# A change to a kernel

A Trainium2 kernel in raw Bass. Each change is traced through the code before it is run; then its result is given, and at the end why.

## The kernel

This version passes the check below. Parts that the changes do not touch are left out, as marked.

~~~python
from contextlib import ExitStack
import concourse.bass as bass
from concourse import mybir
ALU = mybir.AluOpType
ACT = mybir.ActivationFunctionType
AX = mybir.AxisListType
F32 = mybir.dt.float32
BF16 = mybir.dt.bfloat16
F32R = mybir.dt.float32r
I32 = mybir.dt.int32
U32 = mybir.dt.uint32
LN_EPS = 1e-5
# ... lines 13 to 20 left out
def fusion_program(nc, x, txt, ln1_g, ln1_b, w_patch, b_patch, ln2_g, ln2_b, cls_token, pos_emb,
                   w_attn, w_proj, gate_w, w1, b1, w2, b2, out):
    B, C, HH, _ = x.shape
    S, E = txt.shape[1:]
    PS = 16
    G = HH // PS
    T = 1 + G * G + S
    R = B * G
    PD = C * PS * PS
    PC = PD // 128
# ... lines 31 to 51 left out
    HALF = B // 2
    TILES = G
    WP = G // 2
    PROJ, LOGITS = EC * T, 2 * EC * T
    RANKS = EC * T
    TELLS = RANKS + (SECOND + 1) * X
# ... lines 58 to 64 stand in the diff
            return ctx.enter_context(nc.sbuf_tensor(name, shape, dt))
        def sem(name):
            return ctx.enter_context(nc.semaphore(name))
        experts = sb("experts", [128, X, FC * E])
        w2_sb = experts[:, :, :].rearrange("p e (c d) -> p e c d", c=FC)
        w1_ring = sb("w1_ring", [128, RING, EC * F])
        w1_now = w1_ring[:, :, :].rearrange("p s (k f) -> p s k f", k=EC)
        rows_room = sb("rows_room", [128, B * E])
        rows = rows_room[0:T, 0:B * E].rearrange("p (b n) -> p b n", b=B)
# ... lines 74 to 83 left out
        px = carve(C * PS * HH).rearrange("p (c n) -> p c n", c=C)[0:R]
        pxT = carve(PC * G * R).rearrange("p (c u a v r) -> p c u a v r", c=PC, u=WP, a=2, v=2)
        w_patch_sb = carve(PC * E).rearrange("p (c e) -> p c e", c=PC)
        w_nat = carve(4 * EC * E).rearrange("p (n e) -> p n e", n=4 * EC)
        b1_nat = carve(128)[0:X * FC]
        pz = carve(TILES * E).rearrange("p (s n) -> p s n", s=TILES)[0:R]
        b_patch_bc = carve(E)[0:R]
        ln2_g_bc = carve(E)[0:R]
        ln2_b_bc = carve(E)[0:R]
        pos_bc = carve(WP * E).rearrange("p (w n) -> p w n", w=WP)[0:R]
        carve = carver(w1_ring[:, :, :].rearrange("p s n -> p (s n)"))
        cls_pos = carve(2 * E).rearrange("p (s n) -> p s n", s=2)[0:1]
        ln_rows = carve(PD // 2)[0:4]
        pxn = carve(4 * PD).rearrange("p (s n) -> p s n", s=4)[0:R]
# ... lines 98 to 134 left out
        before = sb("before", [T, T], BF16)
# ... lines 136 to 141 left out
        pg = sb("pg", [128, C, 2, PC // C])
        px_six = sb("px_six", [R, G, C, 6])
        pz_six = sb("pz_six", [R, G, 6])
        pmv = sb("pmv", [R, G, 2])
        prs = sb("prs", [R, G, 2])
        zmv = sb("zmv", [R, G, 2])
        zrs = sb("zrs", [R, G, 2])
# ... lines 149 to 198 left out
        bank = [ctx.enter_context(nc.psum_tensor(f"bank{i}", [128, 512], F32)) for i in range(8)]
# ... lines 200 to 203 left out
        pg_ready = sem("pg_ready")
        ld_z = sem("ld_z")
        ld_const = sem("ld_const")
        ld_nat = sem("ld_nat")
        ld_cls = sem("ld_cls")
        ld_txt = sem("ld_txt")
# ... lines 210 to 216 stand in the diff
        st_out = [sem("st_out0"), sem("st_out1")]
        pool_const = sem("pool_const")
        pool_chain = sem("pool_chain")
        cls_done = sem("cls_done")
        v_zero = sem("v_zero")
        v_ones = sem("v_ones")
# ... lines 223 to 227 left out
        px_Tcopied = sem("px_Tcopied")
# ... lines 229 to 232 left out
        pz_biased = sem("pz_biased")
        pz_scaled = sem("pz_scaled")
        pz_done = sem("pz_done")
# ... lines 236 to 247 left out
        xnT_ps = sem("xnT_ps")
        xnT_copied = sem("xnT_copied")
# ... lines 250 to 298 left out
        act_split = sem("act_split")
        gelu_done = sem("gelu_done")
        y_ps = sem("y_ps")
        y_biased = sem("y_biased")
        blk_done = sem("blk_done")
        LN1_EARLY, PEELED = 3, 4
# ... lines 305 to 311 stand in the diff
                step(s, s % 2)
            with eng.Fori(2, B // 2 - 1) as i:
                step(2 * i, 0)
# ... lines 315 to 320 stand in the diff
            return n if not isinstance(n, int) or 0 <= n < B else None
        def early(index, least):
            return isinstance(index, int) and index < least
        block = ctx.enter_context(nc.Block())
        @block.sync
        def _(sp):
            xv = x.rearrange("b c (h p) w -> c b h (p w)", p=PS)
            for c in range(C):
                sp.dma_start(px[:, c, :], xv[c]).then_inc(ld_x[c], 16)
# ... lines 330 to 340 stand in the diff
            sp.dma_start(w_nat[:, 3 * EC:, :], w_proj.rearrange("(m p) e -> p m e", p=128)).then_inc(ld_nat, 16)
            sp.dma_start(cls_pos[:, 0, :], cls_token[0]).then_inc(ld_cls, 16)
            sp.dma_start(cls_pos[:, 1, :], pos_emb[0, 0:1, :]).then_inc(ld_cls, 16)
# ... lines 344 to 368 stand in the diff
            for e in range(X):
                sp.dma_start(w2_sb[:, e], w2[e].rearrange("(c p) d -> p c d", p=128)).then_inc(ld_w2[e], 16)
            def keep(b, par):
                sp.wait_ge(x2n_ready, b + 1)
                sp.dma_start(token_rows[bass.ds(b * T, T), :], x2[:, par, :]).then_inc(st_x2[par], 16)
            def load_w1(k):
                e = sp.value_load(blk_ex[0:1, k:k + 1], min_val=0, max_val=X - 1)
                if k >= RING:
                    sp.wait_ge(hid_ps, 2 * (k - RING + 1))
                sp.dma_start(w1_now[:, k % RING], w1[bass.ds(e, 1)].rearrange("e (k p) f -> p (e k) f", p=128))\
                    .then_inc(ld_w1[k % RING], 16)
            loop_by(2, sp, B - 2, keep)
            sp.wait_ge(blk_ex_done, 1)
# ... lines 382 to 385 left out
            sp.wait_ge(ld_blk[1], 16)
            sp.wait_ge(pv_ps, B)
            load_w1(2)
            sp.wait_ge(proj_ps, B)
            sp.dma_start(b2_bc, b2.partition_broadcast(128)).then_inc(ld_b2, 16)
            load_w1(3)
            sp.wait_ge(blk_ex_done, 2)
# ... lines 393 to 395 left out
        def _(pool):
# ... lines 397 to 435 left out
            def rstd(mv, rs, chain, base):
                n, m, _ = mv.shape
                pool.tensor_tensor(rs[:, :, 1], mv[:, :, 1], eps[0:n, 0:m], ALU.add).then_inc(chain, 1)
# ... lines 439 to 443 left out
            def tile_rstd(t):
                pool.wait_ge(pz_stats, t + 1)
                rstd(zmv[:, t:t + 1, :], zrs[:, t:t + 1, :], pz_pool, t).then_inc(pz_rstd, 1)
            def add_ln2_b(u):
                pool.tensor_tensor(pos_bc[:, u, :], pos_bc[:, u, :], ln2_b_bc, ALU.add).then_inc(posb_done, 1)
            for w in range(G):
                patch_rstd(w)
            pool.wait_ge(v_zero, 2)
            for v in range(2):
                ins = pool.memset(ones_pair[:, v, v * DK:(v + 1) * DK], 1.0)
# ... lines 454 to 464 stand in the diff
                pool.wait_ge(ln1_stats, n + 1)
                rstd(mv1[:, g, :], rs1[:, g, :], ln1_pool, 2 * n).then_inc(ln1_pool, 1)
                pool.wait_ge(ln1_pool, 2 * n + 2)
            def normalise(n, par):
                pool.tensor_tensor(xn[:, par, :], rows[:, n, :],
                                   mv1[:, n, 0:1].to_broadcast([T, E]), ALU.subtract).then_inc(xn_scaled, 1)
                pool.wait_ge(xn_scaled, n - 1)
                pool.tensor_tensor(xn[:, par, :], xn[:, par, :],
                                   rs1[:, n, 0:1].to_broadcast([T, E]), ALU.mult).then_inc(xn_ready, 1)
            ln1_rstd(0)
# ... lines 475 to 481 stand in the diff
                if k >= RING:
                    pool.wait_ge(blk_done, k - RING + 1)
                known = B if k >= EARLY else FIRST
                pool.indirect_dma_start(
                    out=blk_in[:, k % RING, :], out_offset=None, in_=token_rows[0:known * T, :],
# ... lines 487 to 491 left out
                    out=out_rows, out_offset=bass.IndirectOffsetOnAxis(ap=to_row[:, k:k + 1].bitcast(U32), axis=0),
                    in_=blk_out[:, k % 2, :], in_offset=None,
                    bounds_check=last_row, oob_is_err=False).then_inc(st_out[k % 2], 16)
            def attention(s, par):
                ahead, b = entry(s + 2), entry(s - 1)
# ... lines 497 to 502 stand in the diff
                    for image in range(2):
                        pool.wait_ge(st_x2[image], 16 * ((FIRST + 1 - image) // 2))
                    pool.wait_ge(from_row_done, 1)
                    load_block(0)
                    load_block(1)
# ... lines 508 to 528 left out
        def _(act):
            for n, vec in enumerate((ln1_g, ln1_b)):
                act.dma_start(ln_rows[2 * n:2 * n + 2, :], vec.rearrange("(u n) -> u n", u=PC // C)).then_inc(ld_ln, 16)
# ... lines 532 to 534 left out
            for u in range(PC // C):
                act.dma_start(w_patch_sb.rearrange("k (c u) e -> k u c e", c=C)[:, u],
                              w_patch.rearrange("(u k c) e -> u k c e", u=PC // C, c=C)[u]).then_inc(ld_patch, 16)
            act.wait_ge(pg_ready, 1)
            def patch_evict(w):
                first = patch_bank(w)
# ... lines 541 to 547 stand in the diff
            for w in range(G - 1):
                patch_evict(w)
            def keep_wT(g):
                act.wait_ge(wT_ps, g + 1)
                dst = w_attnT[:, :, g * 256:(g + 1) * 256] if g < 3 else w_projT[:, :, :]
                act.activation(dst, bank[6 + g % 2][:, :].rearrange("p (k n) -> p k n", k=EC), ACT.Copy)\
# ... lines 554 to 557 left out
            act.activation(b1T[:, :], bank[6][:, 0:X * FC], ACT.Copy).then_inc(wT_copied, 1)
            act.wait_ge(v_ones, 1)
            act.wait_ge(pairs_known, 1)
            A, V, OX = bank[0], bank[1], bank[7]
            def copy_xnT(n, par):
                act.wait_ge(xnT_ps, n + 1)
                if not early(n, 2):
                    act.wait_ge(v_ps, n - 1)
                act.activation(xnT[:, par, :, :], V[:, E:E + EC * T].rearrange("p (k t) -> p k t", k=EC),
                               ACT.Copy).then_inc(xnT_copied, 1)
            def copy_q(n):
                act.wait_ge(qk_ps, n + 1)
                if not early(n, 1):
# ... lines 571 to 576 left out
            def copy_v(n, par, more=True):
# ... lines 578 to 580 left out
                if not early(n, 2):
                    act.wait_ge(pv_ps, n - 1)
                act.activation(v_pad[:, par, :, 0:4:3, :],
                               V[0:T, 0:E].rearrange("p (g v d) -> p g v d", g=H // 2, v=2), ACT.Copy)\
                   .then_inc(v_copied, 1)
            copy_xnT(0, 0)
# ... lines 587 to 594 stand in the diff
                    act.wait_ge(logit_ps, r)
                act.activation(x2T[:, :, :], OX[:, 0:EC * T].rearrange("p (k t) -> p k t", k=EC),
                               ACT.Copy).then_inc(x2T_copied, 1)
            def keep_ranks():
                act.wait_ge(early_ranks_ps, 1)
                act.activation(count1[:, :], A[0:T, FIRST * X:(FIRST + 1) * X], ACT.Copy).then_inc(ranks_kept, 1)
# ... lines 601 to 605 left out
            def attention(s, par):
                f, n, m, r = entry(s), entry(s + 1), entry(s + 2), entry(s - 2)
                def copy_pT(g, copied=pT_copied):
                    act.wait_ge(pT_ps, NG * f + g + 1)
                    if g == 0 and not early(f, 1):
                        act.wait_ge(pv_ps, f)
                    act.activation(probsT[:, g, :, :, :],
                                   bank[2 + g][0:T, 0:HG * T].rearrange("p (c v t) -> p c v t", c=EC, v=2),
# ... lines 614 to 638 left out
                if m is not None:
                    copy_xnT(m, par)
# ... lines 641 to 648 left out
            def expert(k, par, split=True):
                e = act.value_load(blk_ex[0:1, bass.ds(k, 1)], min_val=0, max_val=X - 1)
                for c in range(FC):
                    if c % 4 == 0:
                        act.wait_ge(hid_ps, 2 * k + c // 4 + 1)
                        if not early(k, 2):
                            act.wait_ge(y_ps, k - 1)
                    ins = act.activation(actT[:, par, c, :],
                                         bank[2 * par + c // 4][:, c % 4 * 128:(c % 4 + 1) * 128],
# ... lines 658 to 678 left out
        def _(pe):
            pe.wait_ge(pool_const, 7)
            def keep_awake(times):
                for n in range(times):
                    pe.matmul(bank[6][0:T, 0:HG * T], ident_bf[:, :], mask_bf[:, :, :].rearrange("p h t -> p (h t)"),
                              start=True, stop=True)
            def patch_T(w):
                first = patch_bank(w)
                pe.wait_ge(px_norm, w + 1)
                if 2 <= w < G - 1:
                    pe.wait_ge(px_Tcopied, w - 1)
                for c in range(PC):
                    ins = pe.transpose(bank[first + c // 3][:, (c % 3) * R:(c % 3 + 1) * R],
                                       pxn[:, w % 4, c * 128:(c + 1) * 128], ident[0:R, 0:R])
                ins.then_inc(px_T, 1)
            def patch_mm(t, passes=range(PC)):
                a, u = t // WP, t % WP
# ... lines 696 to 705 stand in the diff
                    ins.then_inc(pz_ps, 1)
            def weight_T(g):
                if g == 0:
                    pe.wait_ge(ld_nat, 32)
                if g >= 2:
                    pe.wait_ge(wT_copied, g - 1)
                for k in range(EC):
                    for i in range(2):
                        ins = pe.transpose(bank[6 + g % 2][:, k * 256 + i * 128:k * 256 + (i + 1) * 128],
# ... lines 715 to 717 left out
            for c in range(C):
                ins = pe.transpose(bank[7][:, 4 * c:4 * c + 4], ln_rows.rearrange("r (k c) -> r c k", c=C)[:, c, :],
# ... lines 720 to 729 left out
            patch_mm(0, range(0, PC // 2))
            patch_T(3)
            patch_mm(0, range(PC // 2, PC))
# ... lines 733 to 735 left out
            patch_mm(1)
            patch_mm(2)
            weight_T(0)
            patch_mm(3)
            weight_T(1)
            patch_mm(4)
            weight_T(2)
            weight_T(3)
# ... lines 744 to 750 stand in the diff
                pe.wait_ge(xn_ready, n + 1)
                for k in range(EC):
                    ins = pe.transpose(V[:, E + k * T:E + (k + 1) * T], xn[:, par, k * 128:(k + 1) * 128],
                                       ident[0:T, 0:T])
                ins.then_inc(xnT_ps, 1)
            def project_qk(n, par):
                pe.wait_ge(xnT_copied, n + 1)
                for m in range(2 * EC):
                    for k in range(EC):
                        ins = pe.matmul(A[:, m * T:(m + 1) * T], w_attnT[:, k, m * 128:(m + 1) * 128],
                                        xnT[:, par, k, :], start=(k == 0), stop=(k == EC - 1))
                ins.then_inc(qk_ps, 1)
            def project_v(n, par):
                for k in range(EC):
                    ins = pe.matmul(V[0:T, 0:E], xnT[:, par, k, :], w_attnT[:, k, 2 * E:3 * E],
                                    start=(k == 0), stop=(k == EC - 1))
                ins.then_inc(v_ps, 1)
            def mask(g):
                pe.matmul(bank[2 + g][0:T, 0:HG * T], ident_bf[:, :],
# ... lines 770 to 795 left out
                                       ident[0:T, 0:T])
                ins.then_inc(x2T_ps, 1)
            def find_logits(r):
                pe.wait_ge(x2T_copied, r + 1)
                for k in range(EC):
                    ins = pe.matmul(OX[0:T, LOGITS:LOGITS + X], x2T[:, k, :], gate_sb[:, k, :],
# ... lines 802 to 814 stand in the diff
                def probs_T(g):
                    pe.wait_ge(exp_done, NG * f + g + 1)
                    for i in range(HG):
                        ins = pe.transpose(bank[2 + g][0:T, i * T:(i + 1) * T], probs[:, g, i, :], ident[0:T, 0:T])
                    ins.then_inc(pT_ps, 1)
                def probs_copied(g):
# ... lines 821 to 827 left out
                if f is not None:
                    pe.wait_ge(q_copied, f + 1)
                    pe.wait_ge(k_copied, 2 * f + 2)
                    for c in range(EC):
                        for j in range(PAIRS):
                            rows_j = slice(32 * j, 32 * j + 32)
                            ins = pe.matmul(bank[2 + j][0:T, c * 2 * T:(c + 1) * 2 * T], q_sb[rows_j, c, :],
                                            k_pair[rows_j, c, :, :].rearrange("p v t -> p (v t)"),
# ... lines 836 to 841 stand in the diff
                    normed_T(r, par)
                if isinstance(s, int) and s == FIRST + 2:
                    early_ranks()
                if n is not None:
                    project_qk(n, 1 - par)
                if b is not None:
                    pe.wait_ge(o_done, b + 1)
                    for k in range(EC):
                        ins = pe.matmul(O[0:T, PROJ:PROJ + E], oT[:, k, :], w_projT[:, k, :],
                                        start=(k == 0), stop=(k == EC - 1))
                    ins.then_inc(proj_ps, 1)
                if r is not None:
# ... lines 854 to 859 stand in the diff
                    pe.wait_ge(xnT_copied, n + 1)
                    project_v(n, 1 - par)
                if m is not None:
# ... lines 863 to 868 stand in the diff
                        for g in range(NG - 1):
                            next_mask(g)
                    probs_copied(2)
                    probs_copied(3)
                    if b is not None:
                        pe.wait_ge(resid_done, b + 1)
# ... lines 875 to 879 left out
                        pe.wait_ge(tokens_tagged, 1)
                        tell(V[:, 0:2 * EARLY], tagged1, FIRST, 0, 2).then_inc(tokens_ps, 1)
                    for v in range(2):
                        for j in range(PAIRS):
                            out = OX[32 * j:32 * j + 32, EC * T:2 * EC * T]
# ... lines 885 to 890 stand in the diff
                                out = O[32 * j:32 * j + 32, c * T:(c + 1) * T]
                                ins = pe.matmul(out, v_pad[:, par, PAIRS * c + j, 2 * v:2 * v + 2, :]
                                                .rearrange("p u d -> p (u d)"), probsT[:, j, c, v, :],
                                                start=(c == 0 and v == 0), stop=(v == 1), skip_group_check=True)
                    ins.then_inc(pv_ps, 1)
# ... lines 896 to 898 left out
            def block_T(k, slot):
                pe.wait_ge(ld_blk[slot], 16 // RING * (k - slot) + 16)
                if early(k, 1):
# ... lines 902 to 904 left out
                for c in range(EC):
                    ins = pe.transpose(bank[6][:, c * 128:(c + 1) * 128],
                                       blk_in[:, slot, c * 128:(c + 1) * 128], ident[:, :])
                ins.then_inc(blkT_ps, 1)
            def hidden(k, slot, halves=range(FC // 4)):
# ... lines 910 to 912 left out
                for n in halves:
                    if not early(k, 2):
                        pe.wait_ge(gelu_done, 2 * (k - 2) + n + 1)
                    for j in range(4):
                        f = 4 * n + j
                        for c in range(EC):
                            ins = pe.matmul(bank[2 * par + n][:, j * 128:(j + 1) * 128],
# ... lines 920 to 922 left out
            def down(k, par):
                pe.wait_ge(act_split, k - EARLY + 1)
                pe.wait_ge(y_biased, k - 1)
                for c in range(FC):
                    if c % (FC // 2) == 0:
                        pe.wait_ge(w2_split, 2 * (k - EARLY) + c // (FC // 2) + 1)
                    for n, (a, w) in enumerate(((act_up, w2_up), (act_up, w2_low), (act_low, w2_up))):
                        ins = pe.matmul(bank[4 + par][:, 0:E], a[:, c, :], w[:, c, :],
# ... lines 931 to 934 left out
            def down_whole(k, par, e, half):
                if half == 0 and not early(k, 2):
                    pe.wait_ge(y_biased, k - 1)
                pe.wait_ge(gelu_done, 2 * k + half + 1)
                for c in range(half * FC // 2, (half + 1) * FC // 2):
                    ins = pe.matmul(bank[4 + par][:, 0:E], actT[:, par, c, :], w2_sb[:, bass.ds(e, 1), c, :],
                                    start=(c == 0), stop=(c == FC - 1))
                if half:
# ... lines 943 to 955 left out
            tell(bank[5][:, 0:PIECES * EARLY], tagged1, FIRST, 2, 2 + PIECES).then_inc(weights_ps, 1)
# ... lines 957 to 997 left out
        def _(dve):
            patches = px.rearrange("r c (p w q) -> r c w p q", p=PS, w=G)
# ... lines 1000 to 1012 left out
                                  patches[:, :, w], pmv[:, w, 0:1], prs[:, w, 0:1],
                                  ALU.subtract, ALU.mult).then_inc(px_norm, 1)
            def last_evict():
                w = G - 1
                first = patch_bank(w)
                dve.wait_ge(px_T, w + 1)
                for c in range(PC):
                    src = bank[first + c // 3][:, (c % 3) * R:(c % 3 + 1) * R]
                    ins = dve.tensor_scalar(pxT[:, c, w // 2, :, w % 2, :], src.rearrange("p (a r) -> p a r", a=2),
                                            pg[:, c // 2, 0, c % 2:c % 2 + 1], pg[:, c // 2, 1, c % 2:c % 2 + 1],
                                            ALU.mult, ALU.add)
                ins.then_inc(last_Tcopied, 1)
# ... lines 1025 to 1031 stand in the diff
                dve.bn_aggr(zmv[:, t, :], pz_six[:, t, :]).then_inc(pz_stats, 1)
                dve.wait_ge(pz_stats, t + 1)
                dve.scalar_tensor_tensor(out=z, in0=z, scalar=zmv[:, t, 0:1], in1=ln2_g_bc,
                                         op0=ALU.subtract, op1=ALU.mult).then_inc(pz_scaled, 1)
            def tile_rows(t):
                z = pz[:, t, :]
                if t < WP:
                    dve.wait_ge(posb_done, t + 1)
                dve.wait_ge(pz_scaled, t + 1)
                dve.wait_ge(pz_rstd, t + 1)
                dve.scalar_tensor_tensor(out=z, in0=z, scalar=zrs[:, t, 0:1], in1=pos_bc[:, t % WP, :],
                                         op0=ALU.mult, op1=ALU.add).then_inc(pz_done, 1)
            dve.wait_ge(pool_const, 8)
            dve.tensor_reduce(in_pair[:, :], head_of[:, :].rearrange("p (j v) -> p v j", v=2), AX.X, ALU.add)\
               .then_inc(pairs_known, 1)
            dve.wait_ge(pg_ps, 1)
            dve.tensor_copy(pg[:, :, :, :].rearrange("p c n u -> p (c n u)"), bank[7][:, 0:4 * C]).then_inc(pg_ready, 1)
            patch_stats(0)
            patch_stats(1)
            for w in range(G - 2):
                patch_norm(w)
# ... lines 1053 to 1068 stand in the diff
                    dve.wait_ge(ld_rows[1], ROW_LOADS)
                for b in entries:
                    ins = dve.bn_stats(six1[:, b, :], rows[:, b, :])
                ins.then_inc(ln1_chain, 1)
                dve.wait_ge(ln1_chain, n + 1)
                for b in entries:
                    ins = dve.bn_aggr(mv1[:, b, :], six1[:, b, :])
                ins.then_inc(ln1_stats, 1)
            dve.wait_ge(ld_txt, 32)
            dve.wait_ge(ld_rows[0], ROW_LOADS)
            def ln1_norm(b):
                dve.wait_ge(ln1_pool, 2 * b + 2)
                dve.tensor_scalar(xn[:, b, :], rows[:, b, :], mv1[:, b, 0:1], rs1[:, b, 0:1],
                                  ALU.subtract, ALU.mult).then_inc(xn_ready, 1)
            ln1_statistics(0)
            ln1_statistics(1)
# ... lines 1085 to 1094 stand in the diff
                steps[0] += 1
            def linked():
                dve.wait_ge(r_chain, steps[0])
            def then(*results):
                for ins in results:
                    link(ins)
# ... lines 1101 to 1104 left out
            def shift_logits(first, last):
                shape = [T, last - first, X]
                over_x = lmax[:, first:last].unsqueeze(2).to_broadcast(shape)
# ... lines 1108 to 1111 left out
            def number_largest(first, last):
                key = lkey[:, first:last, :]
                linked()
                link(dve.scalar_tensor_tensor(out=key, in0=key, scalar=float(-X),
                                              in1=expert_no[:, :].unsqueeze(1).to_broadcast([T, last - first, X]),
                                              op0=ALU.mult, op1=ALU.add))
# ... lines 1118 to 1120 left out
            def choose(first, last):
                over_x = lfirst[:, first:last].unsqueeze(2).to_broadcast([T, last - first, X])
# ... lines 1123 to 1128 left out
            def compare_counts():
                dve.wait_ge(ranks_kept, 1)
                link(dve.tensor_tensor(many[:, :, 0:FULLS], count1[:, :].unsqueeze(2).to_broadcast([T, X, FULLS]),
                                       filled[:, 1:FULLS + 1].unsqueeze(1).to_broadcast([T, X, FULLS]), ALU.is_ge))
            def sum_full():
                linked()
                link(dve.tensor_reduce(nfull[:, :], many[:, :, 0:FULLS], AX.X, ALU.add))
            def end_full():
                linked()
                link(dve.tensor_tensor_scan(early_end[:, 1:], ones_f[:, :], nfull[:, :], 0.0, ALU.mult, ALU.add))
# ... lines 1139 to 1141 left out
            def compare_blocks(n, ends):
                linked()
                link(dve.tensor_tensor(blk_cmp[:, 0:n, :], blk_no[0:1, 0:n].unsqueeze(2).to_broadcast([1, n, X]),
                                       ends.unsqueeze(1).to_broadcast([1, n, X]), ALU.is_ge))
            def count_ends(n):
                linked()
                link(dve.tensor_reduce(blk_ex_f[:, 0:n], blk_cmp[:, 0:n, :], AX.X, ALU.add))
# ... lines 1149 to 1152 left out
            def early_slots():
                dve.wait_ge(ranks_kept, 2)
                link(dve.scalar_tensor_tensor(out=slot_of[:, 0:FIRST, :],
                                              in0=early_end[:, 0:X].unsqueeze(1).to_broadcast([T, FIRST, X]),
                                              scalar=float(SLOT), in1=ranks[:, 0:FIRST, :],
                                              op0=ALU.mult, op1=ALU.add))
            def find_left_over():
                linked()
                link(dve.scalar_tensor_tensor(out=left_over[:, :, :],
                                              in0=early_end[:, 1:].unsqueeze(1).to_broadcast([T, FIRST, X]),
                                              scalar=float(SLOT), in1=slot_of[:, 0:FIRST, :],
                                              op0=ALU.mult, op1=ALU.is_le))
            def push_left_over():
                linked()
                link(dve.scalar_tensor_tensor(out=slot_of[:, 0:FIRST, :], in0=left_over[:, :, :], scalar=float(AWAY),
                                              in1=slot_of[:, 0:FIRST, :], op0=ALU.mult, op1=ALU.add))
# ... lines 1169 to 1171 left out
            def sum_slots(n):
                linked()
                link(dve.tensor_reduce(pos_f[:, 0:n], slot_of[:, 0:n, :], AX.X, ALU.add))
# ... lines 1175 to 1185 left out
            def find_blocks(into, n, first, blocks):
                linked()
                link(dve.tensor_tensor(into[:, :, :], slot_f[:, 1, 0:n].unsqueeze(2).to_broadcast([T, n, blocks]),
                                       blk_no[:, first:first + blocks].unsqueeze(1).to_broadcast([T, n, blocks]),
                                       ALU.is_equal))
            def find_slots(first, last):
                shape = [T, last - first, SLOT]
                dve.tensor_tensor(in_slot[:, first:last, :], slot_f[:, 0, first:last].unsqueeze(2).to_broadcast(shape),
                                  slot_no[:, :].unsqueeze(1).to_broadcast(shape), ALU.is_equal)\
                   .then_inc(in_slot_done, 1)
            def tag(into, blocks, first, last):
                shape = [T, into.shape[1], last - first, into.shape[3]]
                linked()
                return dve.tensor_tensor(into[:, :, first:last, :], blocks[:, :, :].unsqueeze(2).to_broadcast(shape),
                                         tags[:, 0:into.shape[1], first:last].unsqueeze(3).to_broadcast(shape),
                                         ALU.mult)
            def read_tokens(bank_part, first, n):
                link(dve.tensor_copy(token_of[:, first:first + n], bank_part[:, 0:n]))
                linked()
                link(dve.scalar_tensor_tensor(out=token_of[:, first:first + n], in0=token_of[:, first:first + n],
                                              scalar=float(T), in1=bank_part[:, n:2 * n],
                                              op0=ALU.mult, op1=ALU.add))
                linked()
                dve.tensor_scalar(from_row[:, first:first + n], token_of[:, first:first + n], float(-T), 0.0,
                                  ALU.add, ALU.max).then_inc(from_row_done, 1)
            def sum_exps(part):
                link(dve.tensor_reduce(lsum[:, part], lexp[:, part, :], AX.X, ALU.add))
# ... lines 1213 to 1220 left out
            def read_weights(bank_part, first, n):
                return dve.tensor_reduce(slot_weight[:, first:first + n],
                                         bank_part.rearrange("p (n k) -> p k n", n=PIECES), AX.X, ALU.add)
            dve.wait_ge(pool_const, 14)
            A, V, O, OX = bank[0], bank[1], bank[6], bank[7]
# ... lines 1226 to 1229 left out
            def ln2_norm(b, par):
                dve.wait_ge(ln2_rstd, b + 1)
                if not early(b, 2):
# ... lines 1233 to 1235 left out
            def attention(s, par):
# ... lines 1237 to 1240 left out
                def largest(g):
                    dve.wait_ge(scores_ps, NG * f + g + 1)
                    dve.tensor_reduce(smax[:, g, :], bank[2 + g][0:T, 0:HG * T].rearrange("p (h t) -> p h t", h=HG),
                                      AX.X, ALU.max).then_inc(max_done, 1)
                def subtract_largest(g):
                    dve.wait_ge(max_done, NG * f + g + 1)
                    if g == 0 and not early(f, 1):
                        dve.wait_ge(pT_ps, NG * f)
                    dve.tensor_tensor(probs[:, g, :, :],
                                      bank[2 + g][0:T, 0:HG * T].rearrange("p (h t) -> p h t", h=HG),
                                      smax[:, g, :].unsqueeze(2).to_broadcast([T, HG, T]),
# ... lines 1252 to 1261 left out
                if b is not None:
                    dve.wait_ge(pv_ps, b + 1)
                    dve.wait_ge(rsum_done, b + 1)
                    if not early(b, 1):
# ... lines 1266 to 1268 left out
                if f is not None:
# ... lines 1270 to 1280 left out
                        end_full()
                    largest(3)
                    if routing:
                        cap_full()
                    subtract_largest(2)
                    if routing:
# ... lines 1287 to 1292 stand in the diff
                        keep_experts(0, EARLY)
                if isinstance(s, int) and s + LN1_EARLY < len(LN1_GROUPS):
                    ln1_statistics(s + LN1_EARLY)
                if choosing:
                    keep_logits(r)
                if ending:
# ... lines 1299 to 1301 left out
                if b is not None:
                    res = x2[:, 1 - par, RES:RES + E]
                    dve.wait_ge(proj_ps, b + 1)
                    if not early(b, 2):
                        dve.wait_ge(st_x2[1 - par], 8 * (b - (1 - par)))
                    dve.tensor_tensor(res, O[0:T, PROJ:PROJ + E], rows[:, b, :], ALU.add).then_inc(resid_done, 1)
# ... lines 1308 to 1320 left out
                        weight_piece(first_part, 1)
                    dve.wait_ge(ln2_chain, b + 1)
                if f is not None and not routing:
                    dve.wait_ge(pT_ps, NG * f + 3)
                    if not early(f, 1):
                        dve.wait_ge(pv_ps, f)
# ... lines 1327 to 1332 stand in the diff
                    dve.bn_aggr(mv2[:, 1 - par, :], six2[:, 1 - par, :]).then_inc(ln2_stats, 1)
                if choosing:
                    number_largest(0, FIRST)
                    first_largest(0, FIRST)
                    choose(0, FIRST)
                if routing:
# ... lines 1339 to 1352 left out
            def copy_block(k, par):
                dve.wait_ge(blkT_ps, k + 1)
                if not early(k, 2):
                    dve.wait_ge(hid_ps, 2 * (k - 1))
                dve.tensor_copy(blkT[:, par, :, :], bank[6][:, 0:E].rearrange("p (c t) -> p c t", c=EC))\
# ... lines 1358 to 1370 left out
            def lower_w2(k, half, e):
                part = slice(half * FC // 2, (half + 1) * FC // 2)
                dve.wait_ge(w2_upper, 2 * (k - EARLY) + half + 1)
                dve.tensor_tensor(w2_low[:, part, :], w2_sb[:, bass.ds(e, 1), part, :],
                                  w2_up[:, part, :].bitcast(F32), ALU.subtract).then_inc(w2_split, 1)
            def finish_block(k, slot, e):
# ... lines 1377 to 1379 left out
                if not early(k, 2):
                    dve.wait_ge(st_out[par], 8 * (k - par))
                dve.tensor_tensor(y, bank[4 + par][:, 0:E], b2_bc[:, e, :], ALU.add).then_inc(y_biased, 1)
                dve.wait_ge(y_biased, k + 1)
                dve.wait_ge(ld_blk[slot], 16 // RING * (k - slot) + 16)
                dve.scalar_tensor_tensor(out=y, in0=y, scalar=slot_weight[:, bass.ds(k, 1)],
                                         in1=blk_in[:, slot, RES:RES + E], op0=ALU.mult, op1=ALU.add)\
                   .then_inc(blk_done, 1)
            def turn(base, off, slot, known):
                k = base + off
                split_act(k, slot % 2)
                for half in range(2):
                    lower_w2(k, half, expert_of((base, off), known))
# ... lines 1393 to 1398 left out
            dve.tensor_scalar(to_row[:, 0:EARLY], token_of[:, 0:EARLY], float(-T), None, ALU.add)\
# ... lines 1400 to 1403 left out
            read_weights(bank[5][:, 0:PIECES * EARLY], 0, EARLY).then_inc(early_weights, 1)
# ... lines 1405 to 1413 left out
            then(dve.tensor_tensor(count[:, :], count1[:, :], late[:, SECOND, :], ALU.add),
                 dve.tensor_tensor(ranks[:, FIRST:, :], late[:, 0:SECOND, :],
                                   count1[:, :].unsqueeze(1).to_broadcast([T, SECOND, X]), ALU.add))
            then(dve.tensor_tensor(many[:, :, :], count[:, :].unsqueeze(2).to_broadcast([T, X, NFULL]),
                                   filled[:, :].unsqueeze(1).to_broadcast([T, X, NFULL]), ALU.is_gt))
            then(dve.tensor_reduce(nblk[:, :], many[:, :, :], AX.X, ALU.add))
            then(dve.tensor_tensor_scan(blk_end[:, :], ones_f[:, :], nblk[:, :], 0.0, ALU.mult, ALU.add))
            then(dve.tensor_tensor(late_end[:, :], blk_end[:, :], early_end[:, 1:], ALU.subtract))
            link(dve.scalar_tensor_tensor(out=start[:, :], in0=late_end[:, :], scalar=float(EARLY), in1=nblk[:, :],
                                          op0=ALU.add, op1=ALU.subtract))
            compare_blocks(LATE, late_end[0:1, :])
            link(dve.scalar_tensor_tensor(out=slot_of[:, :, :], in0=start[:, :].unsqueeze(1).to_broadcast([T, B, X]),
                                          scalar=float(SLOT), in1=ranks[:, :, :], op0=ALU.mult, op1=ALU.add))
# ... lines 1427 to 1431 left out
            link(dve.tensor_tensor(pos_f[:, 0:FIRST], pos_f[:, 0:FIRST], away[:, :], ALU.add))
# ... lines 1433 to 1457 left out
            then(dve.tensor_tensor(vacant[:, late_blocks], vacant[:, late_blocks], token_of[:, late_blocks], ALU.add))
            dve.tensor_scalar(to_row[:, late_blocks], vacant[:, late_blocks], float(-T), None, ALU.add)\
# ... lines 1460 to 1473 left out
            for half in range(2):
                lower_w2(k, half, expert_of((0, k), last))
# ... lines 1476 to 1481 left out
def kernel(**inputs):
# ... lines 1483 to 1488 left out
    for name in _INS:
        a = _np.ascontiguousarray(inputs[name])
        arrays[f"in_{name}_dram"] = a
        args.append(nc.dram_tensor(f"in_{name}_dram", a.shape, _mybir.dt.from_np(a.dtype),
# ... lines 1493 to 1496 left out
    args.append(nc.dram_tensor("out_0_dram", shape, _mybir.dt.float32, kind="ExternalOutput").ap())
# ... lines 1498 to 1500 left out
~~~

## The check

Each version is built for the chip and then run in the instruction-level simulator with its race detector on. The run must end, and the outputs must be finite and agree with the reference within bounds. A version can fail by a data race, a semaphore race, a deadlock, NaN or inf, wrong values, a read of memory that it has not written, or a refusal by the build. The simulator fills memory that was never written with NaN and refuses most reads of bytes that still belong to an earlier tile.

## Change 1, to the kernel above

~~~diff
--- before.py
+++ after.py
@@ -58,7 +58,6 @@
     assert EARLY == RING and LATE >= (B * T - EARLY * SLOT + X * (SLOT - 1)) // SLOT
     assert EARLY + LATE <= AWAY // SLOT and FIRST + 1 >= B - 2
     token_rows = nc.dram_tensor("token_rows", [B * T, 2 * E], F32)
-    patch_rows = nc.dram_tensor("patch_rows", [G, R, E], F32)
     out_rows = out.rearrange("b t d -> (b t) d")
     with ExitStack() as ctx:
         def sb(name, shape, dt=F32):
@@ -210,7 +209,6 @@
         ld_rows = [sem("ld_rows0"), sem("ld_rows1")]
         ld_w2 = [sem(f"ld_w2_{e}") for e in range(X)]
         ld_w1 = [sem(f"ld_w1_{s}") for s in range(RING)]
-        st_patch = [sem("st_patch0"), sem("st_patch1")]
         st_x2 = [sem("st_x2_0"), sem("st_x2_1")]
         ld_blk = [sem(f"ld_blk{s}") for s in range(RING)]
         ld_b2 = sem("ld_b2")
@@ -305,7 +303,7 @@
         later = -(-(B - 4) // PEELED)
         LN1_GROUPS = [range(0, 1), range(1, 2), range(2, 4)] + [range(n, min(n + later, B)) for n in range(4, B, later)]
         PATCH_LOADS = 16 * (PC // C)
-        Z_LOADS = 16 * 5
+        Z_LOADS = 16 * (3 + 2 * WP)
         ROW_LOADS = 16 * 2 * WP
         def attention_steps(eng, step):
             for s in range(PEELED):
@@ -315,6 +313,8 @@
                 step(2 * i + 1, 1)
             for s in range(B - 2, B + 1):
                 step(s, s % 2)
+        def product_bank(t):
+            return 6 if t == TILES - 1 else 4 + t % 2
         def patch_bank(w):
             return 6 if w == G - 1 else 2 * (w % 2)
         def entry(n):
@@ -330,11 +330,12 @@
             sp.wait_ge(ld_x[C - 1], 16)
             for dst, vec in ((b_patch_bc, b_patch), (ln2_g_bc, ln2_g), (ln2_b_bc, ln2_b)):
                 sp.dma_start(dst, vec.partition_broadcast(R)).then_inc(ld_z, 16)
-            pos_v = pos_emb[0:1, 1:1 + G * G, :].rearrange("a (h u v) e -> v a h u e", u=WP, v=2)
+            pos_v = pos_emb[0:1, 1:1 + G * G, :].rearrange("a (h u v) e -> v h a u e", u=WP, v=2)
             half = HALF * G
             for v in range(2):
-                sp.dma_start(pos_bc[v * half:(v + 1) * half, :, :], pos_v[v].to_broadcast([HALF, G, WP, E]))\
-                  .then_inc(ld_z, 16)
+                for u in range(WP):
+                    sp.dma_start(pos_bc[v * half:(v + 1) * half, u, :],
+                                 pos_v[v, :, :, u, :].to_broadcast([G, HALF, E])).then_inc(ld_z, 16)
             sp.wait_ge(ld_patch, PATCH_LOADS)
             sp.wait_ge(ld_z, Z_LOADS)
             sp.dma_start(w_nat[:, 0:3 * EC, :], w_attn.rearrange("(m p) e -> p m e", p=128)).then_inc(ld_nat, 16)
@@ -344,25 +345,18 @@
             sp.dma_start(gate_sb[:, :, :], gate_w.rearrange("(k p) x -> p k x", p=128)).then_inc(ld_const, 16)
             sp.dma_start(b1_nat[:, :], b1.rearrange("x (c p) -> (x c) p", p=128)).then_inc(ld_const, 16)
             sp.dma_start(rows[T - S:T, :, :], txt.rearrange("b s e -> s b e")).then_inc(ld_txt, 16)
-            sp.wait_ge(cls_done, 1)
-            sp.dma_start(rows[0:1, :, :], cls_pos[:, 0:1, :].to_broadcast([1, B, E])).then_inc(ld_txt, 16)
-            def store_tile(t):
-                sp.wait_ge(pz_done, t + 1)
-                sp.dma_start(patch_rows[t], pz[:, t, :]).then_inc(st_patch[t % 2], 16)
             def place_tile(t):
                 a, u = t // WP, t % WP
-                sp.wait_ge(st_patch[t % 2], 16 * (t // 2 + 1))
+                sp.wait_ge(pz_done, t + 1)
                 for v in range(2):
                     w = 1 + 2 * u + v
                     sp.dma_start(rows[w:w + G * (G - 1) + 1:G, a * HALF:(a + 1) * HALF, :],
-                                 patch_rows[t, v * half:(v + 1) * half, :].rearrange("(b h) e -> h b e", h=G))\
-                      .then_inc(ld_rows[a], 16)
-            for a in range(2):
-                for t in range(a * WP, (a + 1) * WP):
-                    store_tile(t)
-                    if t > a * WP:
-                        place_tile(t - 1)
-                place_tile((a + 1) * WP - 1)
+                                 pz[v * half:(v + 1) * half, t, :]).then_inc(ld_rows[a], 16)
+            for t in range(TILES):
+                place_tile(t)
+                if t == 0:
+                    sp.wait_ge(cls_done, 1)
+                    sp.dma_start(rows[0:1, :, :], cls_pos[:, 0:1, :].to_broadcast([1, B, E])).then_inc(ld_txt, 16)
             for a in range(2):
                 sp.wait_ge(ld_rows[a], ROW_LOADS)
             sp.wait_ge(wT_copied, 5)
@@ -454,11 +448,9 @@
             ins.then_inc(v_ones, 1)
             pool.wait_ge(ld_z, Z_LOADS)
             pool.wait_ge(px_norm, G)
-            add_ln2_b(0)
-            tile_rstd(0)
-            add_ln2_b(1)
-            add_ln2_b(2)
-            for t in range(1, TILES - 2):
+            for u in range(WP):
+                add_ln2_b(u)
+            for t in range(TILES - 2):
                 tile_rstd(t)
             def ln1_rstd(n):
                 g = slice(LN1_GROUPS[n].start, LN1_GROUPS[n].stop)
@@ -475,7 +467,6 @@
             ln1_rstd(1)
             tile_rstd(TILES - 2)
             ln1_rstd(2)
-            tile_rstd(TILES - 1)
             pool.wait_ge(xn_ready, 2)
             last_row = pool.to_reg(B * T - 1)
             def load_block(k):
@@ -497,6 +488,8 @@
                 if ahead is not None:
                     pool.wait_ge(xnT_ps, s + 1)
                     normalise(ahead, par)
+                if early(s, 1):
+                    tile_rstd(TILES - 1)
                 if isinstance(s, int) and s + LN1_EARLY < len(LN1_GROUPS):
                     ln1_rstd(s + LN1_EARLY)
                 if isinstance(s, int) and s == B:
@@ -541,7 +534,8 @@
                 act.wait_ge(px_T, w + 1)
                 for c in range(PC):
                     src = bank[first + c // 3][:, (c % 3) * R:(c % 3 + 1) * R]
-                    ins = act.activation(pxT[:, c, w // 2, :, w % 2, :], src.rearrange("p (a r) -> p a r", a=2),
+                    ins = act.activation(pxT[:, c, w // 2, :, w % 2, :].rearrange("p a (h b) -> p a h b", h=G),
+                                         src.rearrange("p (a b h) -> p a h b", a=2, h=G),
                                          ACT.Identity, bias=pg[:, c // 2, 1, c % 2:c % 2 + 1],
                                          scale=pg[:, c // 2, 0, c % 2:c % 2 + 1])
                 ins.then_inc(px_Tcopied, 1)
@@ -587,8 +581,8 @@
             copy_q(0)
             copy_k(0, 0)
             copy_k(0, 1)
+            copy_xnT(1, 1)
             copy_v(0, 0)
-            copy_xnT(1, 1)
             def copy_x2T(r):
                 act.wait_ge(x2T_ps, r + 1)
                 if not early(r, 1):
@@ -696,10 +690,10 @@
                 pe.wait_ge(px_Tcopied, min(2 * u + 2, G - 1))
                 if u == WP - 1:
                     pe.wait_ge(last_Tcopied, 1)
-                if t >= 2:
+                if 2 <= t < TILES - 1:
                     pe.wait_ge(pz_biased, t - 1)
                 for c in passes:
-                    ins = pe.matmul(bank[4 + t % 2][0:R, 0:E],
+                    ins = pe.matmul(bank[product_bank(t)][0:R, 0:E],
                                     pxT[:, c, u, a, :, :].rearrange("p v r -> p (v r)"), w_patch_sb[:, c, :],
                                     start=(c == 0), stop=(c == PC - 1))
                 if c == PC - 1:
@@ -744,7 +738,6 @@
             pe.wait_ge(wT_copied, 3)
             pe.wait_ge(ld_const, 32)
             pe.transpose(bank[6][:, 0:X * FC], b1_nat[:, :], ident[0:X * FC, 0:X * FC]).then_inc(wT_ps, 1)
-            patch_mm(5)
             pe.wait_ge(wT_copied, 5)
             A, V, O, OX = bank[0], bank[1], bank[6], bank[7]
             def norm_T(n, par):
@@ -802,13 +795,11 @@
                                     start=(k == 0), stop=(k == EC - 1))
                 ins.then_inc(logit_ps, 1)
             norm_T(0, 0)
-            pe.wait_ge(px_Tcopied, G - 1)
-            project_qk(0, 0)
-            project_v(0, 0)
-            norm_T(1, 1)
-            pe.wait_ge(pz_biased, TILES)
+            pe.wait_ge(pz_biased, TILES - 1)
             for g in range(NG):
                 mask(g)
+            project_qk(0, 0)
+            norm_T(1, 1)
             pe.wait_ge(v_ones, 1)
             def attention(s, par):
                 f, n, m, b, r = entry(s), entry(s + 1), entry(s + 2), entry(s - 1), entry(s - 2)
@@ -836,6 +827,8 @@
                                             start=False, stop=(c == EC - 1))
                             if c == EC - 1:
                                 ins.then_inc(scores_ps, 1)
+                if early(s, 1):
+                    project_v(0, 0)
                 if r is not None:
                     if b is not None:
                         pe.wait_ge(rsum_done, b + 1)
@@ -854,6 +847,8 @@
                     find_logits(r)
                 if f is not None:
                     probs_T(0)
+                if early(s, 1):
+                    patch_mm(TILES - 1, range(0, PC // 2))
                 if n is not None:
                     if f is not None:
                         pe.wait_ge(v_copied, f + 1)
@@ -863,6 +858,8 @@
                     norm_T(m, par)
                 if f is not None:
                     probs_T(1)
+                    if early(s, 1):
+                        patch_mm(TILES - 1, range(PC // 2, PC))
                     probs_T(2)
                     probs_T(3)
                     if n is not None:
@@ -885,6 +882,8 @@
                             ins = pe.matmul(out, ones_pair[:, v, :], probsT[:, j, :, v, :],
                                             start=(v == 0), stop=(v == 1), skip_group_check=True)
                     ins.then_inc(sums_ps, 1)
+                    if early(s, 1):
+                        pe.wait_ge(pz_biased, TILES)
                     for c in range(EC):
                         for v in range(2):
                             for j in range(PAIRS):
@@ -1025,7 +1024,7 @@
             def tile_stats(t):
                 z = pz[:, t, :]
                 dve.wait_ge(pz_ps, t + 1)
-                dve.tensor_tensor(z, bank[4 + t % 2][0:R, 0:E], b_patch_bc, ALU.add).then_inc(pz_biased, 1)
+                dve.tensor_tensor(z, bank[product_bank(t)][0:R, 0:E], b_patch_bc, ALU.add).then_inc(pz_biased, 1)
                 dve.wait_ge(pz_biased, t + 1)
                 dve.bn_stats(pz_six[:, t, :], z).then_inc(pz_chain, 1)
                 dve.wait_ge(pz_chain, t + 1)
@@ -1053,16 +1052,20 @@
                 patch_stats(w + 2)
             patch_norm(G - 2)
             patch_norm(G - 1)
+            dve.wait_ge(ld_z, Z_LOADS)
+            tile_stats(0)
             last_evict()
             dve.wait_ge(ld_z, Z_LOADS)
-            tile_stats(0)
             tile_rows(0)
+            tile_stats(1)
             dve.wait_ge(ld_cls, 32)
             dve.tensor_tensor(cls_pos[:, 0, :], cls_pos[:, 0, :], cls_pos[:, 1, :], ALU.add)\
                .then_inc(cls_done, 1)
-            for t in range(1, TILES - 2):
-                tile_stats(t)
-                tile_rows(t)
+            tile_stats(2)
+            tile_rows(1)
+            tile_rows(2)
+            tile_stats(3)
+            tile_rows(3)
             def ln1_statistics(n):
                 entries = LN1_GROUPS[n]
                 if entries.start <= HALF < entries.stop:
@@ -1085,10 +1088,8 @@
             ln1_norm(0)
             tile_stats(TILES - 2)
             ln1_norm(1)
+            ln1_statistics(2)
             tile_rows(TILES - 2)
-            ln1_statistics(2)
-            tile_stats(TILES - 1)
-            tile_rows(TILES - 1)
             steps = [0]
             def link(ins):
                 ins.then_inc(r_chain, 1)
@@ -1287,6 +1288,8 @@
                         compare_blocks(EARLY, early_end[0:1, 1:])
                         early_slots()
                     subtract_largest(3)
+                    if early(s, 1):
+                        tile_stats(TILES - 1)
                     if routing:
                         count_ends(EARLY)
                         find_left_over()
@@ -1327,6 +1330,8 @@
                     dve.tensor_copy(probsT[:, 2, :, :, :],
                                     bank[4][0:T, 0:HG * T].rearrange("p (c v t) -> p c v t", c=EC, v=2))\
                        .then_inc(pT2_copied, 1)
+                if early(s, 1):
+                    tile_rows(TILES - 1)
                 if r is not None and not choosing:
                     keep_logits(r)
                 if b is not None:
~~~

### Trace

1. Hunks in diff order.
   - DRAM `patch_rows` and semaphores `st_patch` are removed.
   - `Z_LOADS` becomes `16 * (3 + 2 * WP)`. `product_bank(t)` is added: bank 6 for the last tile, else 4 or 5.
   - SP: `pos_bc` is loaded per (v, u) in (h b) partition order. `place_tile` copies `pz` straight into `rows`. The `cls_done` wait moves behind tile 0.
   - Pool: `add_ln2_b` comes first, and `tile_rstd(TILES-1)` moves into attention(0).
   - ACT: `patch_evict` permutes each half from (b h) to (h b). `copy_xnT(1, 1)` now precedes `copy_v(0, 0)`.
   - PE: the last product moves into attention(0) in two halves on bank 6. `project_v(0, 0)` moves into attention(0). The masks wait for `pz_biased` at TILES-1. A wait for TILES goes before PV.
   - DVE: `tile_stats` reads `product_bank`, the tile order changes, and the last tile's stats and rows move into attention(0).

2. Sizes. `patch_mm(0)` to `patch_mm(5)` cover TILES = G = 6, so WP = 3. The calls agree with PC = 6 for C = 3. B is not printed; B = 16 serves as an example, giving R = 96, HALF = 8, half = 48. The finding below needs only HALF above 1.

3. `Z_LOADS` = 16 * 9 = 144. SP issues three vector loads plus 2 * 3 position loads on `ld_z`, 16 each, 144 in total. Every printed wait takes the full count, so no partial count can satisfy one. `ROW_LOADS` = 96, and each half a gets three tiles times two copies, 96. Both counts agree.

4. Position rows. `pos_v[v, :, :, u, :]` is [6, 1, E], broadcast to [6, 8, E] and poured into [48, E]. Could unequal ranks be refused? The passing version poured [8, 6, 3, E] into [48, 3, E], so a shape difference of this kind had been built. Partition v*48 + h*8 + b now holds the embedding of row h, column 2u+v. The SBUF side steps one partition per row in dim 0.

5. `place_tile`: the destination `rows[w:w+31:6, a*8:(a+1)*8, :]` is [6, 8, E], with partitions in dim 0 only. The source is 48 partitions of `pz`. Read in order, source row i goes to h = i // 8, b = i % 8. The SBUF source needs no later-dim partition step. This requires `pz` rows in (h b) order for both v. `sp.wait_ge(pz_done, t + 1)` follows the DVE write, so the read is ordered.

6. Who makes that order? `px` is loaded with `xv = x.rearrange("b c (h p) w -> c b h (p w)")`, so its partition is b*6 + h. Each PE transpose turns this into bank columns (a b h). ACT's new `patch_evict` writes `"p a (h b) -> p a h b"` from `"p (a b h) -> p a h b"`: dst strides are 96, 8, 1 and src strides 48, 1, 6. That is three free dims and matching shapes. It converts w = 0 to 4, as `for w in range(G - 1)` says.

7. What of w = 5? `last_evict` on DVE has `w = G - 1` and writes `pxT[:, c, w // 2, :, w % 2, :]`, which is u = 2, v = 1, from `src.rearrange("p (a r) -> p a r", a=2)`. No hunk touches this line; the hunks only move the call. So the slice keeps column r = b*6 + h, while every consumer expects r = h*8 + b.
   - For tiles t = 2 (a=0, u=2) and t = 5 (a=1, u=2), lhsT `pxT[:, c, u, a, :, :]` flattened as (v r) gives output partitions 48 to 95 from this slice.
   - Partition 48 + 1 holds image 0, row 1. `place_tile` sends it to h = 0, b = 1.
   - Equality needs 6b + h = 8h + b, so 5b = 7h. Only (0,0) and (7,5) satisfy it, so 46 of 48 patches land in another image or row, most of them with the position embedding of another row.
   - Could a later step undo it? Bias and LN2 act per partition, and the printed `tile_rows` adds `pos_bc` at the same partition. Nothing permutes back. The data are initialised and finite, but wrong.

8. Could a deadlock be met first? PE attention(0): scores need `q_copied` and `k_copied`; `project_v(0, 0)` then lets ACT's `copy_v(0, 0)` run. `probs_T(0)` needs exp of group 0. `patch_mm(5)` needs `px_Tcopied` 5 and `last_Tcopied` 1, both earlier. `project_v(1)` needs `v_copied` 1 and `xnT_copied` 2. ACT's `copy_xnT(1, 1)` needs `xnT_ps` 2, from `norm_T(1, 1)` issued before attention. `norm_T(2)` needs Pool's normalise(2), after `ln1_rstd(2)`, whose statistics DVE issues before attention. The second half raises `pz_ps` to 6.

9. DVE reaches `tile_stats(5)` after `subtract_largest(3)`, so the exps it waits behind have been fed. `pz_biased` reaches 6 and releases PV. Pool's `tile_rstd(5)` waits `pz_stats` 6, then DVE's `tile_rows(5)` waits `pz_rstd` 6. `ln1_statistics(3)` covers entries 4 to 7, all in half 0; the wait on `ld_rows[1]` first comes with entries 8 to 11, in step 1, after `pz_done` 6. No cycle appears in the printed lines.

10. Early order: DVE `tile_stats(0)` needs `pz_ps` 1. Product 0 needs `px_Tcopied` 2 and not `last_Tcopied`, so putting it before `last_evict` closes. Product 2 needs `last_Tcopied`, and DVE gives it before `tile_stats(1)`. SP's tile 0 wait precedes `cls_done`, and DVE issues `tile_rows(0)` before the cls add.

11. Bank 6: the b1 transpose is read out by ACT before PE passes `wT_copied` 5. The last product fills it, DVE reads it, and `pe.wait_ge(pz_biased, TILES)` holds PV. The split group is not cut by another `start` in bank 6: `project_v` uses bank 1, transposes of probs banks 2 and 3, and b and r are None at s = 0. Banks 4 and 5 carry tiles 3 and 4 last, and `pz_biased` 5 covers both before the masks.

12. Bank 1: may ACT's `copy_xnT(1, 1)` meet PE's `project_v(0, 0)`? The columns differ (E upward against 0:E), but `k_copied` comes before `copy_xnT(1, 1)` on ACT, so nothing printed orders the two on the one bank. The Trainium skill's PSUM page says such an overlap in one bank and quadrant collides on hardware even at disjoint columns. In the old order `norm_T(1, 1)` could likewise meet `copy_v(0, 0)` in that bank, and the steady loop still has that pair. The overlap depends on timing: `project_v` follows all four score groups. It stays a possible fault.

13. Memory reuse: `w2_sb` loads follow full `ld_rows`, which imply the last product and its `pz` are consumed. The removed semaphores have no printed user left.

14. Ranking: the unconverted `last_evict` is certain on every schedule and scrambles image column 5 for nearly all of its patches. The bank 1 overlap is only possible. The forecast is a run that ends with finite outputs far outside the bounds.

Verdict before the run: it gives wrong values (chance of passing: 4 in 100).

### Result

The version failed with a data race.

~~~text
PsumBankConflict: PSUM bank conflict (core 0): PE WRITE(bank1) and the earlier Activation READ(bank1) both use PSUM bank 1, partitions 0-31, and nothing orders them: the earlier instruction is Activation instruction #45 and engine PE is only synchronized with Activation instructions through #44.
Prior Instruction I-904 : ACT Activation wait:S[xnT_ps]>=2 out=[dt.float32@work_set+740:[[5120, 128], [1, 228]]] in=[dt.float32@bank1_set+256:[[512, 128], [1, 228]], 0, 1, 0] func=ActivationFunctionType.Copy  update:S[xnT_copied]++1
Current Instruction I-1997 :  PE Matmult out=[dt.float32@bank1_set:[[512, 114], [1, 256]]] in=[dt.float32@attn_w_set+512:[[2048, 128], [1, 256]], dt.float32@work_set+512:[[5120, 128], [1, 114]]] start_tensor_calc=True stop_tensor_calc=False tile_size=(128, 128) tile_position=(0, 0) 
~~~

## Trying a fix

Step 12 found this: I-904 is `copy_xnT(1, 1)`, ACT #45; I-1997 is `project_v(0, 0)`, and PE knows ACT only through #44. PE must wait for `xnT_copied` 2. Step 7's separate unpermuted `last_evict` also needs its (h b) order.

~~~diff
--- before.py
+++ after.py
@@ -829,4 +829,5 @@
                                 ins.then_inc(scores_ps, 1)
                 if early(s, 1):
+                    pe.wait_ge(xnT_copied, 2)
                     project_v(0, 0)
                 if r is not None:
@@ -1018,5 +1019,6 @@
                 for c in range(PC):
                     src = bank[first + c // 3][:, (c % 3) * R:(c % 3 + 1) * R]
-                    ins = dve.tensor_scalar(pxT[:, c, w // 2, :, w % 2, :], src.rearrange("p (a r) -> p a r", a=2),
+                    ins = dve.tensor_scalar(pxT[:, c, w // 2, :, w % 2, :].rearrange("p a (h b) -> p a h b", h=G),
+                                            src.rearrange("p (a b h) -> p a h b", a=2, h=G),
                                             pg[:, c // 2, 0, c % 2:c % 2 + 1], pg[:, c // 2, 1, c % 2:c % 2 + 1],
                                             ALU.mult, ALU.add)
~~~

The wait puts the bank 1 read before the product. It cannot block: `norm_T(1, 1)` is issued earlier, and ACT copies it before `copy_v(0, 0)`. The third `xnT_copied` increment follows `v_ps` 1, hence the wait. The DVE eviction now matches ACT's order with three free dims. The remaining risk is a conflict hidden behind the first, or one that turns on a left-out line. Chance of passing: 83 in 100.

The patched version passed the check.

The pass confirms that the wait removes the reported conflict and that no further fault shows in this check; neither version was run on a chip. The patch cures the fault. It gives up only the overlap of `copy_xnT(1, 1)` with `project_v(0, 0)`, and PE needs the same count before `project_v(1, 1)` anyway. The `last_evict` hunk rests on the arithmetic of step 7, since no run tested it alone.

## Why change 1 failed

The deciding rule is in the message and in the Trainium skill's PSUM page: two engines on one bank and quadrant need an order, whatever the addresses. Before the change PE's own queue supplied it: `project_v(0, 0)` stood before `norm_T(1, 1)`, whose `xnT_ps` 2 releases the read.

On a chip nothing orders the pair in the failing version either. If they overlap, that page gives error 1004 and mostly wrong data in the reader; whether they do overlap is a matter of timing, not run. The unpermuted slice would give wrong values on a chip at every run.

The trace in hindsight. Step 12 found the pair and the missing order, then called it only "a possible fault" because the overlap "depends on timing". The checker needs no overlap: it reports a pair of two engines on one bank and quadrant that nothing orders. Step 14 therefore ranked it below the wrong values, though a race stops the run before outputs are compared.

Step 12 also likened it to the old order and "the steady loop" without checking. In the loop, `pe.wait_ge(xnT_copied, n + 1)` stands directly before `project_v(n, 1 - par)`; the call at step 0 lacked its like. The pair that step 12 named there is another one, `norm_T` against `copy_v`. `norm_T` itself waits only for `xn_ready`, and the first lines of `copy_v`, where its waits would stand, are left out. But the kernel before the change and the patched version passed a check that reports such unordered pairs, so the runs speak against the claim that the two could meet.

Step 9 miscounts the LN1 groups of its own example. For B = 16, `later` is 3, because `PEELED` is 4. So `ln1_statistics(3)` covers entries 4 to 6, and the group that waits for `ld_rows[1]` is 7 to 9. That group still comes in step 1, so the conclusion about deadlock is unchanged.

Steps 6 and 7, on `last_evict`, hold by their arithmetic. The failing run stopped before any output was compared, and the patched version converts the slice as well, so no run shows that fault by itself.

To carry over. When a PE write is moved past the transpose that releases another engine's read of the same PSUM bank, check that something orders the two again, for example a wait before the write for a semaphore raised by that read or by an instruction ordered after it; disjoint columns and likely timing do not supply the order.
